# A change to a kernel

A Trainium2 kernel in raw Bass. Each change is traced through the code before it is run; then its result is given, and at the end why.

## The inputs

The reference program's inputs, by name, type and shape:

~~~text
x: float32 [12500, 128]
src: int32 [200000]
dst: int32 [200000]
edge_attr_128: float32 [200000, 128]
edge_attr_13: float32 [200000, 13]
edge_attr_16: float32 [200000, 16]
edge_type_8: int32 [200000]
L0_gnn_W: float32 [128, 128]
L0_gnn_att_src: float32 [128]
L0_gnn_att_dst: float32 [128]
L0_gnn_bias: float32 [128]
L0_gnn_gamma: float32 [128]
L0_gnn_beta: float32 [128]
L1_gnn_W: float32 [128, 128]
L1_gnn_att_src: float32 [4, 32]
L1_gnn_att_dst: float32 [4, 32]
L1_gnn_W_edge: float32 [13, 128]
L1_gnn_att_edge: float32 [4, 32]
L1_gnn_bias: float32 [128]
L1_gnn_ln_gamma: float32 [128]
L1_gnn_ln_beta: float32 [128]
L2_gnn_u: float32 [64, 128]
L2_gnn_W1: float32 [384, 128]
L2_gnn_b1: float32 [128]
L2_gnn_W2: float32 [128, 128]
L2_gnn_b2: float32 [128]
L2_gnn_W3: float32 [128, 128]
L2_gnn_b3: float32 [128]
L3_gnn_W_rel: float32 [8, 128, 128]
L3_gnn_W_self_w: float32 [128, 128]
L3_gnn_W_self_b: float32 [128]
~~~

## The kernel

This version passes the check below. Parts that the changes do not touch are left out, as marked.

~~~python
from typing import Callable
from contextlib import ExitStack
from dataclasses import dataclass
import math
import numpy as np
import concourse.bass as bass
from concourse import mybir
F32 = mybir.dt.float32
I32 = mybir.dt.int32
ALU = mybir.AluOpType
ACT = mybir.ActivationFunctionType
AX = mybir.AxisListType.X
P = 128
D = 128
GC = 16
# ... lines 16 to 32 left out
    def __init__(self, sem, base=0):
        self.sem, self.base = sem, base
    def at(self, n):
        return self.sem, self.base + n
class Steps(Signal):
    n = 0
    def up(self):
        self.n += 1
        return self.n
def build(nc, io, n_nodes, n_edges):
    NJ, EC = padded_sizes(n_nodes, n_edges)
    NP, EP = P * NJ, P * EC
    NG = EC // GC
    CH = chunk_len(EP)
    NCH = EP // CH
    JB = max(d for d in range(1, 8) if NJ % d == 0)
    NK = NJ // JB
# ... lines 50 to 53 left out
    def dram(name, shape, dt=F32):
        return nc.dram_tensor(name, list(shape), dt).ap()
    class Layer:
        def __init__(self, name, heads, edge_terms):
            self.name = name
            self.H, self.C = heads, D // heads
            self.NW = heads * (self.C + 1)
            self.M0 = self.NW
            self.A0 = self.NW + heads
            self.AE = heads if edge_terms else 0
            self.W = self.A0 + self.AE
            self.WN = self.NW + self.AE
            self.table = dram(f"table_{name}", [NP, self.W])
            self.sums = dram(f"sums_{name}", [EP + P, self.W])
            self.dst_logit = dram(f"dst_logit_{name}", [EP + NP, heads])
            self.node_logit = dram(f"node_logit_{name}", [NP, heads])
# ... lines 70 to 75 stand in the diff
    ctx = ExitStack()
    n_buffers = [0]
    shared = {}
    def sem(name):
        return Signal(ctx.enter_context(nc.semaphore(name)))
    def sem_of(kind, total):
        if kind not in shared:
            shared[kind] = [ctx.enter_context(nc.semaphore(kind)), 0]
        signal = Signal(*shared[kind])
        shared[kind][1] += total
        return signal
    def turns(n, depth, slot):
        return (n - slot + depth - 1) // depth
    def buffers(where):
        def sb(name, shape, dt=F32):
            n_buffers[0] += 1
            return where.enter_context(nc.sbuf_tensor(f"{name}_{n_buffers[0]}", list(shape), dt))
        return sb
    sb_kept = buffers(ctx)
    ps = ctx.enter_context(nc.psum_tensor("ps", [P, 8, 512], F32))
# ... lines 96 to 102 stand in the diff
    cut_all = sb_kept("cut_all", [P, 1])
    head_row = sb_kept("head_row", [P, 1], I32)
    sum_row = sb_kept("sum_row", [P, NJ], I32)
    start_row = sb_kept("start_row", [P, NJ], I32)
    has = sb_kept("has", [P, NJ])
    no_edge = sb_kept("no_edge", [P, NJ])
    inv_deg = sb_kept("inv_deg", [P, NJ])
    mean_rs = sb_kept("mean_rs", [P, NJ])
    mean_nb = sb_kept("mean_nb", [P, NJ])
    node_a = sb_kept("node_logit_a", [P, NJ, A.H])
    node_b = sb_kept("node_logit_b", [P, NJ, B.H])
    stats = sb_kept("stats", [P, 2, JB, 6])
    mv = sb_kept("mv", [P, 2, JB, 2])
    std = sb_kept("std", [P, 2, JB])
    until_edges_b = ExitStack()
    sb_edges = buffers(until_edges_b)
    src = sb_edges("src_i", [P, EC], I32)
    cut = sb_edges("cut", [P, EC])
    stage_done = sem("stage_done")
    step = Steps(ctx.enter_context(nc.semaphore("vector_step")))
# ... lines 123 to 125 left out
    def bc(ap, shape):
        return ap.broadcast_to(shape)
    def over_nodes(ap):
        return bc(ap.unsqueeze(1), [P, JB, D])
# ... lines 130 to 135 left out
    def cols(g):
        return slice(g * GC, (g + 1) * GC)
    def groups_of(ap):
        return ap[0:EP, :].rearrange("(p c) w -> p c w", c=EC)
    class Weights:
        def __init__(self, L, sb, w_dram, att_src, att_dst):
# ... lines 142 to 146 left out
            self.loaded = sem_of("layer_weights_loaded", 48)
            self.ready = sem_of("layer_weights_ready", 1)
        def load(self, e):
            L = self.L
            e.dma_start(self.w[:, :, :], self.w_dram.rearrange("k (h c) -> k h c", h=L.H)).then_inc(self.loaded.sem, 16)
            for i, att in enumerate((self.att_src, self.att_dst)):
                e.dma_start(self.att[:, i, :, :].rearrange("p h c -> p (h c)"),
                            att.broadcast_to([P, D])).then_inc(self.loaded.sem, 16)
        def extend(self, e, step):
            L, ext = self.L, self.ext
            e.memset(ext[:, :], 0.0).then_inc(step.sem, 1)
            zeroed = step.up()
            e.wait_ge(*self.loaded.at(48))
            for i in range(2):
                e.tensor_tensor(self.prod[:, i, :, :], self.w[:, :, :], self.att[:, i, :, :],
                                ALU.mult).then_inc(step.sem, 1)
                step.up()
            e.wait_ge(*step.at(zeroed))
            e.tensor_copy(ext[:, 0:L.NW].rearrange("p (h c) -> p h c", h=L.H)[:, :, 0:L.C],
                          self.w[:, :, :]).then_inc(step.sem, 1)
            step.up()
            e.wait_ge(*step.at(step.n - 1))
            e.tensor_reduce(ext[:, L.M0:L.M0 + L.H], self.prod[:, 0, :, :], AX, ALU.add).then_inc(step.sem, 1)
            step.up()
            e.wait_ge(*step.at(step.n))
            e.tensor_reduce(ext[:, L.W:L.W + L.H], self.prod[:, 1, :, :], AX, ALU.add).then_inc(self.ready.sem, 1)
    class Table:
        def __init__(self, L, sb, weights, node_l):
# ... lines 175 to 178 left out
            self.rows = sb("rows", [P, 2, JB, L.W])
            self.varied = sem_of("table_var", NK)
            self.rooted = sem_of("table_root", NK)
            self.scaled = sem_of("table_scale", NK)
            self.normed = sem_of("table_normed", NK)
            self.transposed = sem_of("table_transposed", NK)
            self.turned_v = sem_of("table_turned_vector", NK)
            self.turned_s = sem_of("table_turned_scalar", NK)
            self.projected = sem_of("table_projected", NK)
            self.copied = sem_of("table_copied", NK)
            self.filled = sem_of("table_filled", NK)
            self.stored = [sem_of(f"table_stored{i}", 16 * turns(NK, 2, i)) for i in range(2)]
            self.logits_stored = sem_of("table_logits_stored", 16)
        def v_stats(self, e, k, step):
# ... lines 193 to 195 left out
            for b in range(JB):
                e.bn_stats(stats[:, s, b, :], data[:, b, :]).then_inc(step.sem, 1)
                step.up()
            e.wait_ge(*step.at(step.n))
            for b in range(JB):
                e.bn_aggr(mv[:, s, b, :], stats[:, s, b, :]).then_inc(step.sem, 1)
                step.up()
# ... lines 203 to 207 left out
        def v_scale(self, e, k, step):
# ... lines 209 to 211 left out
            e.wait_ge(*step.at(step.up()))
# ... lines 213 to 223 left out
        def t_turn(self, e, k):
# ... lines 225 to 228 left out
            for b in range(JB):
                i = e.transpose(ps[:, b // 4, (b % 4) * P:(b % 4 + 1) * P], self.hn[:, k % 2, b, :], ident[:, :])
            i.then_inc(self.transposed.sem, 1)
        def v_turn(self, e, k):
# ... lines 233 to 236 left out
            e.tensor_copy(self.hT[:, k % 2, 0:n * P], ps[:, 0, 0:n * P]).then_inc(self.turned_v.sem, 1)
        def s_turn(self, e, k):
# ... lines 239 to 242 left out
            e.activation(self.hT[:, k % 2, i * P:(i + n) * P], ps[:, 1, 0:n * P], ACT.Copy).then_inc(self.turned_s.sem, 1)
        def t_project(self, e, k):
# ... lines 245 to 251 left out
            for b in range(JB):
                i = e.matmul(ps[:, 2 + b // 3, (b % 3) * WX:(b % 3 + 1) * WX],
                             self.hT[:, k % 2, b * P:(b + 1) * P], self.weights.ext[:, :], start=True, stop=True)
            i.then_inc(self.projected.sem, 1)
        def s_copy(self, e, k):
            L, WX = self.L, self.WX
            e.wait_ge(*self.projected.at(k + 1))
            if k >= 2:
                e.wait_ge(*self.stored[k % 2].at(16 * (k // 2)))
            for i in range(0, JB, 3):
                n = min(3, JB - i)
                at = ps[:, 2 + i // 3, 0:n * WX].rearrange("p (n w) -> p n w", w=WX)
                e.activation(self.rows[:, k % 2, i:i + n, :], at[:, :, 0:L.W], ACT.Copy)
                done = e.activation(self.node_l[:, k * JB + i:k * JB + i + n, :], at[:, :, L.W:WX], ACT.Copy)
            done.then_inc(self.copied.sem, 1)
        def v_fill(self, e, k):
            L = self.L
            one = self.rows[:, k % 2, :, 0:L.NW].rearrange("p j (h c) -> p j h c", h=L.H)[:, :, :, L.C]
            e.wait_ge(*self.copied.at(k + 1))
            e.memset(one, 1.0).then_inc(self.filled.sem, 1)
        def q_store(self, e, k):
            e.wait_ge(*self.filled.at(k + 1))
            e.dma_start(self.L.table.rearrange("(p j) w -> p j w", j=NJ)[:, span(k), :],
                        self.rows[:, k % 2, :, :]).then_inc(self.stored[k % 2].sem, 16)
        def q_logits(self, e):
            e.wait_ge(*self.copied.at(NK))
            e.dma_start(self.L.node_logit.rearrange("(p j) h -> p j h", j=NJ),
                        self.node_l[:, :, :]).then_inc(self.logits_stored.sem, 16)
        def q_end(self, e):
            for i in range(2):
                e.wait_ge(*self.stored[i].at(16 * ((NK - i + 1) // 2)))
            e.wait_ge(*self.logits_stored.at(16))
    def graph_stage(local):
        sb = buffers(local)
        dst = sb("dst_i", [P, EC], I32)
        typ = sb("typ_i", [P, EC], I32)
        dst_f = sb("dst_f", [P, EC])
        last_i = sb("last_i", [P, NCH], I32)
        last_f = sb("last_f", [P, NCH])
        zero = sb("zero", [P, EC])
        tmp_e = sb("tmp_e", [P, EC])
        prev_i = sb("prev_i", [P, 1], I32)
        prev_f = sb("prev_f", [P, 1])
        iot = sb("iot", [P, NJ + 1], I32)
        level = sb("threshold", [P, NJ + 1])
        col_i = sb("col_i", [P, P], I32)
# ... lines 298 to 303 stand in the diff
        NPIECE = 2 * JB
        piece = sb("piece", [P, NPIECE, CH])
        fine = sb("fine", [P, 2, CH])
        quotient = sb("quotient", [P, NJ], I32)
        s1, s2, s3, s4, s5, s6 = [sb(f"s{i}", [P, NJ]) for i in range(1, 7)]
# ... lines 309 to 319 stand in the diff
        zero_stored = sem("zero_stored")
        counted_off = sem("iotas")
        piece_known = sem("piece_known")
        piece_fetched = [sem(f"piece_fetched{i}") for i in range(2)]
        piece_counted = sem("piece_counted")
        start_known = sem("start_known")
        scattered = sem("scattered_a")
        N_ZERO = 16 * (A.H + B.H)
        def levels(k):
            return range(k * JB + (k > 0), (k + 1) * JB + 1)
        def sync(e):
            e.dma_start(dst[:, :], io["dst"]).then_inc(dst_loaded.sem, 16)
            e.wait_ge(*dst_floated.at(1))
            e.dma_start(dst_float.rearrange("a b -> (a b)").rearrange("(p c) -> p c", c=EC),
                        dst_f[:, :]).then_inc(float_stored.sem, 16)
            weights.load(e)
            for i in range(NK // 2):
                two = slice(2 * i * JB, 2 * (i + 1) * JB)
                e.dma_start(x[:, two, :], io["x"][:, two, :]).then_inc(x_loaded[i].sem, 16)
            e.wait_ge(*zeroed.at(1))
            for L in (A, B):
                flat = L.dst_logit[0:EP, :].rearrange("(p c) h -> p (c h)", c=EC)
                for h in range(L.H):
                    e.dma_start(flat[:, h * EC:(h + 1) * EC], zero[:, :]).then_inc(zero_stored.sem, 16)
# ... lines 344 to 349 stand in the diff
        def scalar(e):
            e.dma_start(last_i[:, :], io["dst_last"][0:1, :].broadcast_to([P, NCH])).then_inc(ends_loaded.sem, 16)
            e.dma_start(src[:, :], io["src"]).then_inc(edges_loaded.sem, 16)
            e.dma_start(typ[:, :], io["edge_type"]).then_inc(edges_loaded.sem, 16)
            e.dma_start(prev_i[:, :], io["dst_prev"]).then_inc(prev_loaded.sem, 16)
            for i in range(NK + 3):
                if inside(i - 3):
                    table.s_copy(e, i - 3)
                if inside(i - 2):
                    table.s_turn(e, i - 2)
                if inside(i - 1):
# ... lines 361 to 363 left out
        def gpsimd(e):
            e.iota(iot[:, :], [[1, NJ + 1]], base=-1, channel_multiplier=NJ).then_inc(counted_off.sem, 1)
            e.iota(col_i[:, :], [[1, P]], base=0, channel_multiplier=-1).then_inc(counted_off.sem, 1)
            e.iota(own_i[:, :], [[0, 1]], base=0, channel_multiplier=EC).then_inc(counted_off.sem, 1)
            e.wait_ge(*float_stored.at(16))
            for i in range(NK + 7):
                if inside(i - 7):
# ... lines 371 to 375 left out
                    for j in range(k * JB, (k + 1) * JB):
                        e.indirect_dma_start(
                            out=A.dst_logit, out_offset=bass.IndirectOffsetOnAxis(ap=start_row[:, j:j + 1], axis=0),
                            in_=node_a[:, j, :], in_offset=None).then_inc(scattered.sem, 16)
                if inside(i):
                    e.wait_ge(*piece_known.at(i + 1))
                    for j in levels(i):
                        if j >= NPIECE:
                            e.wait_ge(*piece_counted.at(j - NPIECE + 1))
                        e.indirect_dma_start(
                            out=piece[:, j % NPIECE, :], out_offset=None, in_=dst_float,
                            in_offset=bass.IndirectOffsetOnAxis(ap=q_i[:, j:j + 1], axis=0)
                        ).then_inc(piece_fetched[i % 2].sem, 16)
            e.wait_ge(*scattered.at(16 * NJ))
        def vector(e):
            def then(i):
                i.then_inc(step.sem, 1)
                return step.up()
            def coarse(k):
                js = levels(k)
                for n, j in enumerate(js):
# ... lines 397 to 427 left out
            def edge_places():
                then(e.memset(keep[:, 0:1], 0.0))
                t = then(e.tensor_tensor(keep[:, 1:EC], dst_f[:, 1:EC], dst_f[:, 0:EC - 1], ALU.is_equal))
                yield
                e.wait_ge(*step.at(t))
                then(e.tensor_scalar(cut[:, :], keep[:, :], BIG, -BIG, ALU.mult, ALU.add))
                yield
                e.wait_ge(*prev_loaded.at(16))
                t = then(e.tensor_copy(prev_f[:, :], prev_i[:, :]))
                e.wait_ge(*step.at(t))
                t = then(e.tensor_tensor(keep_all[:, :], prev_f[:, :], dst_f[:, EC - 1:EC], ALU.is_equal))
# ... lines 439 to 441 left out
                t = then(e.tensor_scalar(tmp_e[:, :], dst_f[:, :], dst_f[:, 0:1], None, ALU.is_equal, ALU.add,
                                         accum_out=hc[:, :]))
                e.wait_ge(*step.at(t))
                t = then(e.scalar_tensor_tensor(hc[:, :], hc[:, :], -1.0, own_f[:, :], ALU.add, ALU.add))
                e.wait_ge(*step.at(t))
                then(e.tensor_copy(head_row[:, :], hc[:, :]))
                then(e.tensor_copy(dst_first[:, :], dst[:, 0:1]))
                yield
                e.wait_ge(*edges_loaded.at(32))
                then(e.tensor_copy(tmp_e[:, :], src[:, :]))
                e.wait_ge(*zero_stored.at(N_ZERO))
                t = then(e.tensor_copy(zero[:, :], typ[:, :]))
                yield
                e.wait_ge(*step.at(t))
# ... lines 456 to 462 stand in the diff
            weights.extend(e, step)
            e.memset(zero[:, :], 0.0).then_inc(zeroed.sem, 1)
            then(e.memset(ones[:, :], 1.0))
            e.wait_ge(*counted_off.at(3))
            then(e.tensor_scalar(ident[:, :], col_i[:, :], 0.0, None, ALU.is_equal))
            then(e.tensor_copy(own_f[:, :], own_i[:, :]))
            then(e.tensor_copy(level[:, :], iot[:, :]))
            e.wait_ge(*ends_loaded.at(16))
            t = then(e.tensor_copy(last_f[:, :], last_i[:, :]))
            e.wait_ge(*step.at(t))
            places = edge_places()
            for i in range(NK + 7):
# ... lines 475 to 481 left out
                if inside(i - 3):
                    e.wait_ge(*x_loaded[(i - 3) // 2].at(16))
# ... lines 484 to 490 left out
            start, end = cnt[:, 0:NJ], cnt[:, 1:NJ + 1]
# ... lines 492 to 496 left out
            t = then(e.tensor_scalar(s2[:, :], s1[:, :], 1.0 / EC, None, ALU.mult))
# ... lines 498 to 504 left out
            t = then(e.scalar_tensor_tensor(s3[:, :], s2[:, :], float(-EC), s1[:, :], ALU.mult, ALU.add))
            e.wait_ge(*step.at(t))
            then(e.tensor_scalar(s6[:, :], s3[:, :], float(EC), None, ALU.is_ge))
# ... lines 508 to 513 left out
            t = then(e.tensor_scalar(s3[:, :], s2[:, :], float(EC), None, ALU.mult))
# ... lines 515 to 534 left out
    class Expand:
        def __init__(self, L, dst_l):
            self.L, self.dst_l = L, dst_l
            self.loaded = sem_of("dst_logits_loaded", 16)
            self.first = sem_of("first_logit", 16)
        def q_load(self, e):
            e.dma_start(self.dst_l[:, :, :], self.L.dst_logit[0:EP, :].rearrange("(p c) h -> p c h", c=EC)
                        ).then_inc(self.loaded.sem, 16)
        def p_first(self, e):
            e.wait_ge(*self.loaded.at(16))
            e.indirect_dma_start(
                out=self.dst_l[:, 0, :], out_offset=None, in_=self.L.node_logit,
                in_offset=bass.IndirectOffsetOnAxis(ap=dst_first[:, 0:1], axis=0)).then_inc(self.first.sem, 16)
        def v_spread(self, e):
            e.wait_ge(*self.first.at(16))
            for h in range(self.L.H):
                e.tensor_tensor_scan(self.dst_l[:, :, h], keep[:, :], self.dst_l[:, :, h], 0.0, ALU.mult, ALU.add)
    def expand_a_stage(dst_l, proj, we, att_e):
# ... lines 553 to 555 left out
        def sync(e):
            expand.q_load(e)
            e.dma_start(we[:, :, :, :].rearrange("p k h c -> p (k h c)"),
                        io["b_w_edge"].rearrange("k d -> (k d)").unsqueeze(0).broadcast_to([P, EF * D])
                        ).then_inc(loaded.sem, 16)
            e.dma_start(att_e[:, :, :].rearrange("p h c -> p (h c)"),
                        io["b_att_edge"].rearrange("h c -> (h c)").unsqueeze(0).broadcast_to([P, D])
                        ).then_inc(loaded.sem, 16)
        def vector(e):
            e.wait_ge(*loaded.at(32))
            e.tensor_tensor(we[:, :, :, :], we[:, :, :, :], bc(att_e[:, :, :].unsqueeze(1), [P, EF, B.H, B.C]),
# ... lines 567 to 574 left out
    class Crossing:
        def __init__(self, name, sb, sums, W, tail, L=None):
# ... lines 577 to 595 left out
            self.head_fetched = sem_of(f"{kind}_head_fetched", 16)
            self.row_stored = sem_of(f"{kind}_row_stored", 16)
            self.for_tensor = sem_of(f"{kind}_for_tensor", turns_of)
            self.by_tensor = sem_of(f"{kind}_by_tensor", turns_of)
            self.for_exp = sem_of(f"{kind}_for_exp", turns_of - 2)
            self.by_exp = sem_of(f"{kind}_by_exp", turns_of - 2)
            self.row_ready = sem_of(f"{kind}_row_ready", 1)
        def p_head(self, e):
            e.indirect_dma_start(out=self.head[:, :], out_offset=None, in_=self.sums[0:EP, :],
                                 in_offset=bass.IndirectOffsetOnAxis(ap=head_row[:, 0:1], axis=0)
# ... lines 606 to 614 left out
        def tensor(self, e):
            n = 0
            if self.L:
                H = self.L.H
                e.wait_ge(*self.for_tensor.at(1))
                e.transpose(ps[0:H, 0, P:2 * P], self.mcut[:, :], ident[:, :])
                e.transpose(ps[0:H, 0, 0:P], self.tail[:, self.L.M0:self.L.M0 + H], ident[:, :]
                            ).then_inc(self.by_tensor.sem, 1)
                e.wait_ge(*self.for_tensor.at(2))
                e.transpose(ps[:, 1, 0:H], self.run[:, 1:P + 1], ident[0:H, 0:H])
                e.transpose(ps[:, 1, H:2 * H], self.run[:, 0:P], ident[0:H, 0:H]).then_inc(self.by_tensor.sem, 1)
                n = 2
            e.wait_ge(*self.for_tensor.at(n + 1))
            for i, a, w in self.parts:
                e.transpose(ps[0:w, 2, i * P:(i + 1) * P], self.xs[:, a:a + w], ident[:, :])
                done = e.transpose(ps[0:w, 3, i * P:(i + 1) * P], self.ys[:, a:a + w], ident[:, :])
            done.then_inc(self.by_tensor.sem, 1)
            e.wait_ge(*self.for_tensor.at(n + 2))
            for i, a, w in self.parts:
                done = e.transpose(ps[:, 4, a:a + w], self.cT[0:w, i, 0:P], ident[0:w, 0:w])
            done.then_inc(self.by_tensor.sem, 1)
        def vector(self, e):
            L, W, WN = self.L, self.W, self.WN
            head, xs, ys, cT, tail = self.head, self.xs, self.ys, self.cT, self.tail
            def then(i):
                i.then_inc(step.sem, 1)
                return step.up()
            then(e.memset(cT[:, :, 0:1], 0.0))
            n = 0
            if L:
# ... lines 645 to 650 left out
                e.tensor_copy(mcut[:, :], bc(cut_all[:, :], [P, H])).then_inc(self.for_tensor.sem, 1)
                e.wait_ge(*self.by_tensor.at(1))
                t = then(e.tensor_copy(mrow[:, :], ps[0:H, 0, 0:2 * P]))
# ... lines 654 to 657 left out
                t = then(e.tensor_copy(m[:, :], ps[:, 1, 0:2 * H]))
# ... lines 659 to 663 left out
                if L.AE:
                    then(e.tensor_copy(xs[:, L.NW:WN], tail[:, L.A0:L.W]))
                    then(e.tensor_copy(ys[:, L.NW:WN], bc(keep_all[:, :], [P, L.AE])))
                e.wait_ge(*self.by_exp.at(1))
                then(e.tensor_tensor(heads(xs[:, 0:L.NW]), heads(tail[:, 0:L.NW]),
                                     bc(ex[:, 0:H].unsqueeze(2), wide), ALU.mult))
                e.tensor_copy(heads(ys[:, 0:L.NW]), bc(ex[:, H:2 * H].unsqueeze(2), wide)
                              ).then_inc(self.for_tensor.sem, 1)
                n = 2
            else:
                then(e.tensor_copy(xs[:, :], tail))
                e.tensor_copy(ys[:, :], bc(keep_all[:, :], [P, D])).then_inc(self.for_tensor.sem, 1)
            e.wait_ge(*self.by_tensor.at(n + 1))
            for i, a, w in self.parts:
                then(e.tensor_copy(self.xT[0:w, i, :], ps[0:w, 2, i * P:(i + 1) * P]))
                t = then(e.tensor_copy(self.yT[0:w, i, :], ps[0:w, 3, i * P:(i + 1) * P]))
# ... lines 680 to 685 left out
            if L:
# ... lines 687 to 691 left out
                if L.AE:
                    then(e.tensor_tensor(head[:, L.A0:L.W], head[:, L.A0:L.W], ps[:, 4, L.NW:WN], ALU.add))
                e.wait_ge(*self.by_exp.at(2))
                then(e.tensor_tensor(heads(head[:, 0:L.NW]), heads(head[:, 0:L.NW]),
                                     bc(ex[:, 0:H].unsqueeze(2), wide), ALU.mult))
                t = then(e.tensor_tensor(heads(xs[:, 0:L.NW]), heads(ps[:, 4, 0:L.NW]),
                                         bc(ex[:, H:2 * H].unsqueeze(2), wide), ALU.mult))
# ... lines 699 to 702 left out
            else:
                e.wait_ge(*self.by_tensor.at(n + 2))
                e.tensor_tensor(head[:, :], head[:, :], ps[:, 4, 0:D], ALU.add).then_inc(self.row_ready.sem, 1)
    def attention_edges(L, sb, dst_l, edge_logit, attr=None, feat_dram=None, proj=None):
        H, C, NW, name = L.H, L.C, L.NW, L.name
        NS = 6 if attr is None else 5
        AHEAD = NS - 2
        NA = 4
        rows = sb("edge_rows", [P, NS, GC, L.W])
# ... lines 712 to 715 left out
        gathered = [sem_of(f"edges_gathered{i}", 16 * GC * turns(NG, NS, i)) for i in range(NS)]
        stored = [sem_of(f"edges_stored{i}", 16 * turns(NG, NS, i)) for i in range(NS)]
        exped = sem_of("edges_exped", NG)
        for_exp = sem_of("edges_for_exp", NG)
        summed = sem_of("edges_summed", NG)
        crossing = Crossing(f"cross_{name}", sb, L.sums, L.W, rows[:, (NG - 1) % NS, GC - 1, :], L)
        if H == 1:
            weighted = sem(f"edges_{name}_weighted")
        if attr is not None:
# ... lines 725 to 728 left out
            crossing_attr = Crossing("cross_attr", sb, sums_attr, D, attrs[:, (NG - 1) % NA, GC - 1, :])
# ... lines 730 to 734 left out
        def gpsimd(e):
            for g in range(NG):
                s = g % NS
                if g >= NS:
                    e.wait_ge(*stored[s].at(16 * (g // NS)))
                if g >= NS - 1:
                    e.wait_ge(*summed.at(g - NS + 2))
                for c in range(GC):
                    e.indirect_dma_start(
                        out=rows[:, s, c, :], out_offset=None, in_=L.table,
                        in_offset=bass.IndirectOffsetOnAxis(ap=src[:, g * GC + c:g * GC + c + 1], axis=0)
                    ).then_inc(gathered[s].sem, 16)
            for g in range(NG - NS, NG):
                e.wait_ge(*stored[g % NS].at(16 * (g // NS + 1)))
            crossing.p_head(e)
            if attr is not None:
                for g in range(NG - NA, NG):
                    e.wait_ge(*attr_stored[g % NA].at(16 * (g // NA + 1)))
                crossing_attr.p_head(e)
        def sync(e):
            def load(g):
                if attr is not None:
                    if g >= NA:
                        e.wait_ge(*attr_stored[g % NA].at(16 * (g // NA)))
                    if g >= NA - 1:
                        e.wait_ge(*attr_summed.at(g - NA + 2))
                    e.dma_start(attrs[:, g % NA, :, :], attr[:, cols(g), :]).then_inc(attr_loaded[g % NA].sem, 16)
                if feat_dram is not None:
                    if g >= 2:
                        e.wait_ge(*feats_used.at(g - 1))
                    e.dma_start(feats[:, g % 2, :, :], feat_dram[:, cols(g), :]).then_inc(feats_loaded[g % 2].sem, 16)
            for g in range(2):
                load(g)
            for g in range(NG):
                if g + 2 < NG:
                    load(g + 2)
                e.wait_ge(*summed.at(g + 1))
                e.dma_start(groups_of(L.sums)[:, cols(g), :], rows[:, g % NS, :, :]).then_inc(stored[g % NS].sem, 16)
# ... lines 773 to 776 left out
            for g in range(NG - NS, NG):
                e.wait_ge(*stored[g % NS].at(16 * (g // NS + 1)))
# ... lines 779 to 796 left out
        def vector(e):
            def then(i):
                i.then_inc(step.sem, 1)
                return step.up()
            def logits(g):
                s, b = g % NS, g % 2
                R = rows[:, s, :, :]
                e.wait_ge(*gathered[s].at(16 * GC * (g // NS + 1)))
# ... lines 805 to 839 left out
                e.tensor_tensor(wd[:, b, GC:2 * GC, :], wd[:, b, GC:2 * GC, :],
                                bc(cut[:, cols(g)].unsqueeze(2), [P, GC, H]), ALU.add).then_inc(for_exp.sem, 1)
                yield
                then(e.tensor_copy(R[:, :, L.M0:L.M0 + H], run[:, b, 1:GC + 1, :]))
                if feat_dram is not None:
# ... lines 845 to 850 left out
                    e.tensor_reduce(edge_logit[:, cols(g), :], prod[:, :, :, :], AX, ALU.add).then_inc(feats_used.sem, 1)
            def running_sums(g):
# ... lines 853 to 861 left out
                for c in range(GC):
# ... lines 863 to 867 left out
                    if c == 0:
                        e.wait_ge(*summed.at(g))
# ... lines 870 to 885 left out
                    else:
                        i.then_inc(summed.sem, 1)
                    yield
                    if attr is not None:
                        at = attrs[:, g % NA, c, :]
                        before = attrs[:, g % NA, c - 1, :] if c else attrs[:, (g - 1) % NA, GC - 1, :]
# ... lines 892 to 910 left out
            e.wait_ge(*summed.at(NG))
            crossing.vector(e)
            if attr is not None:
                e.wait_ge(*attr_summed.at(NG))
                e.wait_ge(*crossing.row_ready.at(1))
# ... lines 916 to 921 left out
    class NodeSums:
        def __init__(self, name, sb, sums, W, depth=2):
            self.sums, self.depth = sums, depth
            self.buf = sb(name, [P, depth, JB, W])
            self.fetched = [sem_of(f"{name}_fetched{i}", 16 * JB * turns(NK, depth, i)) for i in range(depth)]
        def p_fetch(self, e, k):
            for b in range(JB):
                j = k * JB + b
                e.indirect_dma_start(out=self.buf[:, k % self.depth, b, :], out_offset=None, in_=self.sums,
                                     in_offset=bass.IndirectOffsetOnAxis(ap=sum_row[:, j:j + 1], axis=0)
# ... lines 932 to 934 left out
    class AttentionNodes:
        def __init__(self, L, sb, node_l, out_of):
# ... lines 937 to 944 left out
            self.own_loaded = [sem_of(f"own_loaded{i}", 16 * turns(NK, 2, i)) for i in range(2)]
            self.for_exp = sem_of("self_for_exp", NK)
            self.exped = sem_of("self_exped", NK)
            self.joined = sem_of("joined", NK)
# ... lines 949 to 958 left out
            def then(i):
                i.then_inc(step.sem, 1)
                return step.up()
# ... lines 962 to 985 left out
        def v_join(self, e, k, step):
            def then(i):
                i.then_inc(step.sem, 1)
                return step.up()
# ... lines 990 to 1008 left out
            e.tensor_tensor(self.out_of(k).rearrange("p j (h c) -> p j h c", h=H), a[:, :, :, 0:C],
                            bc(den.unsqueeze(3), [P, JB, H, C]), ALU.mult).then_inc(self.joined.sem, 1)
    def rows_valid(j):
        return (n_nodes - j + NJ - 1) // NJ
    def nodes_a_stage(local):
        sb = buffers(local)
# ... lines 1015 to 1062 left out
        def gpsimd(e):
            for k in range(NK):
                nodes.p_fetch(e, k)
            for k in range(NK):
                e.wait_ge(*table.copied.at(k + 1))
                for j in range(k * JB, (k + 1) * JB):
                    e.indirect_dma_start(
                        out=B.dst_logit, out_offset=bass.IndirectOffsetOnAxis(ap=start_row[:, j:j + 1], axis=0),
                        in_=node_b[:, j, :], in_offset=None).then_inc(scattered.sem, 16)
            e.wait_ge(*scattered.at(16 * NJ))
        def vector(e):
            def then(i):
                i.then_inc(step.sem, 1)
                return step.up()
# ... lines 1077 to 1096 left out
            e.tensor_scalar(scale[:, :], ps[:, 1, 0:D], 1.0 / n_nodes, EPS, ALU.mult, ALU.add).then_inc(for_root.sem, 1)
# ... lines 1098 to 1141 left out
    class Norm:
# ... lines 1143 to 1165 left out
        def v_scale(self, e, k, step):
# ... lines 1167 to 1171 left out
            e.wait_ge(*step.at(step.up()))
# ... lines 1173 to 1181 left out
    def nodes_b_stage(local, own_part):
        sb = buffers(local)
# ... lines 1184 to 1195 left out
        NSR = 3
        rel = sb("rel", [P, NSR, NREL, D])
        rel_stored = [sem(f"rel_stored{i}") for i in range(NSR)]
# ... lines 1199 to 1222 left out
        def sync(e):
            for i, name in enumerate(("b_bias", "b_gamma", "b_beta", "c_b3")):
                e.dma_start(par[:, i, :], io[name].broadcast_to([P, D])).then_inc(bars_loaded.sem, 16)
            for i in range(N_STEP):
                if inside(i):
                    nodes.q_own(e, i)
                if inside(i - 14):
                    for j in range((i - 14) * JB, (i - 13) * JB):
                        e.wait_ge(*rel_copied_s.at(j + 1))
                        e.wait_ge(*rel_copied_v.at(j + 1))
                        e.dma_start(table_rel.rearrange("(p j r) d -> p j (r d)", j=NJ, r=NREL)[:, j, :],
                                    rel[:, j % NSR, :, :].rearrange("p r d -> p (r d)")
                                    ).then_inc(rel_stored[j % NSR].sem, 16)
            for i in range(NSR):
                e.wait_ge(*rel_stored[i].at(16 * ((NJ - i + NSR - 1) // NSR)))
        def gpsimd(e):
            for i in range(NK + 8):
                if inside(i - 7):
# ... lines 1241 to 1243 left out
                    e.tensor_tensor(at, at, bc(has[:, span(k)].unsqueeze(2), [P, JB, D]), ALU.mult
# ... lines 1245 to 1261 left out
        def scalar(e):
# ... lines 1263 to 1271 left out
            def turn(k, transposed, turned, out, bank):
                i, n = HALVES[1]
                e.wait_ge(*transposed.at(k + 1))
                e.activation(out[:, i * P:(i + n) * P], ps[:, bank, 0:n * P], ACT.Copy).then_inc(turned.sem, 1)
            def relu(k, product, hidden, out, bank, bias):
                e.wait_ge(*product.at(k + 1))
                for h, (i, n) in enumerate(HALVES):
                    done = e.activation(out[:, i * P:(i + n) * P], ps[:, bank + h, 0:n * P], ACT.Relu, bias=bias)
                done.then_inc(hidden.sem, 1)
            def relation(k, b):
                j = k * JB + b
                e.wait_ge(*rel_product.at(j + 1))
                if j >= NSR:
                    e.wait_ge(*rel_stored[j % NSR].at(16 * (j // NSR)))
                half = NREL // 2
                e.activation(rel[:, j % NSR, 0:half, :].rearrange("p r d -> p (r d)"),
                             ps[:, 4 + 2 * (j % 2), 0:half * D], ACT.Copy).then_inc(rel_copied_s.sem, 1)
# ... lines 1289 to 1296 left out
            for i in range(N_STEP):
# ... lines 1298 to 1301 left out
                if inside(i - 13):
                    turn(i - 13, h3_transposed, h3_turned_s, h3_chunk(i - 13), 1)
# ... lines 1304 to 1315 left out
                if inside(i - 8):
                    turn(i - 8, at_transposed, at_turned_s, aT, 1)
# ... lines 1318 to 1341 left out
                if inside(i - 7):
                    turn(i - 7, h2_transposed, h2_turned_s, hT2[:, (i - 7) % 2, :], 3)
        def vector(e):
            def then(i):
                i.then_inc(step.sem, 1)
                return step.up()
            def turn(k, transposed, turned, out, bank):
                n = HALVES[0][1]
                e.wait_ge(*transposed.at(k + 1))
                e.tensor_copy(out[:, 0:n * P], ps[:, bank, 0:n * P]).then_inc(turned.sem, 1)
            def relation(k, b):
                j, half = k * JB + b, NREL // 2
                e.wait_ge(*rel_product.at(j + 1))
                if j >= NSR:
                    e.wait_ge(*rel_stored[j % NSR].at(16 * (j // NSR)))
                e.tensor_copy(rel[:, j % NSR, half:NREL, :].rearrange("p r d -> p (r d)"),
                              ps[:, 5 + 2 * (j % 2), 0:half * D]).then_inc(rel_copied_v.sem, 1)
            def add_product(k):
                e.wait_ge(*product_3.at(k + 1))
                e.wait_ge(*x_biased.at(k + 1))
                for h, (i, n) in enumerate(HALVES):
                    at = x[:, k * JB + i:k * JB + i + n, :].rearrange("p j d -> p (j d)")
                    done = e.tensor_tensor(at, at, ps[:, 2 + h, 0:n * P], ALU.add)
# ... lines 1365 to 1387 left out
            e.tensor_tensor(b12[:, 2:3], b12[:, 0:1], ps[:, 0, 0:1], ALU.add).then_inc(bias_1.sem, 1)
            for i in range(N_STEP):
                if inside(i - 12):
                    norm3.v_scale(e, i - 12, step)
                if inside(i - 13):
                    turn(i - 13, h3_transposed, h3_turned_v, h3_chunk(i - 13), 0)
# ... lines 1394 to 1399 left out
                if inside(i - 8):
                    turn(i - 8, at_transposed, at_turned_v, aT, 0)
# ... lines 1402 to 1424 left out
                if inside(i - 7):
                    turn(i - 7, h2_transposed, h2_turned_v, hT2[:, (i - 7) % 2, :], 2)
        def tensor(e):
            def turn(bank, data):
                for h, (i, n) in enumerate(HALVES):
                    for m in range(n):
                        done = e.transpose(ps[:, bank + h, m * P:(m + 1) * P], data[:, i + m, :], ident[:, :])
                return done
            def product(bank, weights):
                for h, (i, n) in enumerate(HALVES):
                    for m, (w, data) in enumerate(weights):
                        done = e.matmul(ps[:, bank + h, 0:n * P], w, data[:, i * P:(i + n) * P], start=(m == 0),
                                        stop=(m == len(weights) - 1))
                return done
            def relation(k, b):
# ... lines 1440 to 1446 left out
                for h in range(2):
                    done = e.matmul(ps[:, 4 + 2 * (j % 2) + h, 0:half * D], own_part[:, j, :],
# ... lines 1449 to 1469 left out
            e.matmul(ps[:, 0, 0:1], w1[:, 2, :], u0[:, :], start=True, stop=True).then_inc(u_product.sem, 1)
            e.wait_ge(*bias_1.at(1))
            for i in range(N_STEP):
                if inside(i - 13):
                    e.wait_ge(*norm3.normed.at(i - 12))
                    free_low(i - 13, i - 10, i - 8)
                    turn(0, hn3[:, :, :]).then_inc(h3_transposed.sem, 1)
                if inside(i - 14):
                    relation(i - 14, 0)
                if inside(i - 11):
                    e.wait_ge(*hidden_2.at(i - 10))
                    free_high(i - 11, i - 9, i - 7)
                    for h, (a, n) in enumerate(HALVES):
                        for m in range(n):
                            done = e.matmul(ps[:, 2 + h, m * P:(m + 1) * P], mid2[:, (a + m) * P:(a + m + 1) * P],
# ... lines 1485 to 1500 left out
                if inside(i - 8):
# ... lines 1502 to 1505 left out
                        e.wait_ge(*product_1.at(k))
                    turn(0, attr.buf[:, k % 2, :, :]).then_inc(at_transposed.sem, 1)
                if inside(i - 7):
                    k = i - 7
                    e.wait_ge(*norm2.normed.at(k + 1))
                    free_high(i - 10, i - 8, i - 7)
                    turn(2, hn2[:, k % 2, :, :]).then_inc(h2_transposed.sem, 1)
                for b in range(3, JB):
                    if inside(i - 14):
                        relation(i - 14, b)
# ... lines 1516 to 1554 stand in the diff
            e.dma_start(b_self[:, :], io["d_self_b"].broadcast_to([P, D])).then_inc(self_loaded.sem, 16)
        def tensor(e):
            e.wait_ge(*self_loaded.at(32))
            for i, j0 in enumerate(own_blocks):
                if i >= 2:
                    e.wait_ge(*own_added.at(i - 1))
                for j in range(j0, min(j0 + 4, NJ)):
                    done = e.matmul(ps[:, 6 + i % 2, (j - j0) * P:(j - j0 + 1) * P], own_part[:, j, :], w_self[:, :],
                                    start=True, stop=True)
# ... lines 1564 to 1603 stand in the diff
                    e.wait_ge(*out_stored[k % 3].at(16 * (k // 3)))
                sums.p_fetch(e, k)
        def vector(e):
            def then(i):
                i.then_inc(step.sem, 1)
                return step.up()
            for k in range(NK):
                r = sums.buf[:, k % 3, :, :]
                sums.wait(e, k)
                t = then(e.tensor_tensor(r, r, bc(inv_deg[:, span(k)].unsqueeze(2), [P, JB, D]), ALU.mult))
                e.wait_ge(*step.at(t))
                t = then(e.tensor_tensor(r, r, chunk(own_part, k), ALU.add))
                e.wait_ge(*step.at(t))
                e.scalar_tensor_tensor(r, r, 0.0, chunk(x, k), ALU.max, ALU.add).then_inc(out_ready.sem, 1)
        def sync(e):
            for k in range(NK):
                e.wait_ge(*out_ready.at(k + 1))
                e.dma_start(chunk(io["out"].rearrange("(p j) d -> p j d", j=NJ), k), sums.buf[:, k % 3, :, :]
                            ).then_inc(out_stored[k % 3].sem, 16)
            for i in range(3):
                e.wait_ge(*out_stored[i].at(16 * ((NK - i + 2) // 3)))
        return Programs(sync, nothing, gpsimd, vector, nothing)
    with ctx:
        with ExitStack() as local:
            graph = graph_stage(local)
        edge_logit = sb_edges("edge_logit", [P, EC, B.H])
        with ExitStack() as local:
            sb = buffers(local)
            dst_l = sb("dst_logit", [P, EC, A.H])
# ... lines 1633 to 1639 left out
        with ExitStack() as local:
            sb = buffers(local)
            dst_l = sb("dst_logit", [P, EC, B.H])
# ... lines 1643 to 1645 left out
        own_part = sb_kept("own_part", [P, NJ, D])
        with ExitStack() as local:
            nodes_b = nodes_b_stage(local, own_part)
        with ExitStack() as local:
            edges_rel = edges_rel_stage(local, own_part)
        with ExitStack() as local:
            nodes_rel = nodes_rel_stage(local, own_part)
# ... lines 1653 to 1748 left out
def kernel(**inputs):
# ... lines 1750 to 1755 left out
    def padded(v, rows, fill=0):
        return np.concatenate([v, np.full((rows - v.shape[0],) + v.shape[1:], fill, v.dtype)])
# ... lines 1758 to 1803 left out
~~~

## The check

Each version is built for the chip and then run in the instruction-level simulator with its race detector on. The run must end, and the outputs must be finite and agree with the reference within bounds. A version can fail by a data race, a semaphore race, a deadlock, NaN or inf, wrong values, a read of memory that it has not written, or a refusal by the build. The simulator fills memory that was never written with NaN and refuses most reads of bytes that still belong to an earlier tile. The race detector takes semaphore waits and drains, with what follows from them, as order. Queue order serves between TensorE's matmuls and transposes, except in the row-tile case below; on another engine it does not order a compute instruction's write after an earlier compute instruction's read, whatever the distance. It also counts as data races, when nothing orders them, two engines on one PSUM bank and 32-partition quadrant, reads included; two matmuls from different row tiles of one tiling mode into one bank and quadrant; and two Pool instructions in which different Q7 cores both read or both write the same 16 partitions, the cores being counted from each operand's start partition. A wait on an engine's compute instruction covers its earlier compute instructions. Most reads of SBUF or PSUM bytes last written under another tensor's name are refused, padding included.

## Change 1, to the kernel above

~~~diff
--- before.py
+++ after.py
@@ -70,6 +70,7 @@
     A = Layer("a", 1, False)
     B = Layer("b", io["b_att_src"].shape[0], True)
     sums_attr = dram("sums_attr", [EP + P, D])
+    rel_rows = dram("rel_rows", [P, EC], I32)
     table_rel = dram("table_rel", [NP * NREL, D])
     sums_rel = dram("sums_rel", [EP + P, D])
     dst_float = dram("dst_float", [NCH, CH])
@@ -96,7 +97,6 @@
     x = sb_kept("x", [P, NJ, D])
     ident = sb_kept("ident", [P, P])
     ones = sb_kept("ones", [P, P])
-    rel_row = sb_kept("rel_row", [P, EC], I32)
     dst_first = sb_kept("dst_first", [P, 1], I32)
     keep = sb_kept("keep", [P, EC])
     keep_all = sb_kept("keep_all", [P, 1])
@@ -298,6 +298,7 @@
         own_i = sb("own_i", [P, 1], I32)
         own_f = sb("own_f", [P, 1])
         junk = sb("junk", [P, 2, NCH])
+        rel_row = sb("rel_row", [P, EC], I32)
         q = sb("piece_of", [P, NJ + 1])
         q_i = sb("q_i", [P, NJ + 1], I32)
         cnt = sb("cnt", [P, NJ + 1])
@@ -309,11 +310,13 @@
         hc = sb("head_count", [P, 1])
         weights = Weights(A, sb, io["a_w"], io["a_att_src"], io["a_att_dst"])
         table = Table(A, sb, weights, node_a)
-        dst_loaded = sem("dst_loaded")
-        ends_loaded = sem("ends_loaded")
+        dst_loaded = sem_of("data_loaded0", 16)
+        ends_loaded = sem_of("data_loaded1", 16)
         edges_loaded = sem("edges_loaded")
-        prev_loaded = sem("prev_loaded")
-        x_loaded = [sem(f"x_loaded{i}") for i in range(NK // 2)]
+        prev_loaded = sem_of("data_loaded2", 16)
+        x_loaded = [sem_of(f"x_chunk_loaded{i}", 16) for i in range(NK // 2)]
+        rel_known = sem("rel_known")
+        rel_stored = sem_of("data_loaded3", 16)
         dst_floated = sem("dst_floated")
         float_stored = sem("float_stored")
         zeroed = sem("zeroed")
@@ -344,6 +347,9 @@
             for k in range(NK):
                 table.q_store(e, k)
             table.q_logits(e)
+            e.wait_ge(*rel_known.at(1))
+            e.dma_start(rel_rows, rel_row[:, :]).then_inc(rel_stored.sem, 16)
+            e.wait_ge(*rel_stored.at(16))
             e.wait_ge(*float_stored.at(16))
             e.wait_ge(*zero_stored.at(N_ZERO))
             table.q_end(e)
@@ -456,7 +462,7 @@
                 t = then(e.scalar_tensor_tensor(tmp_e[:, :], tmp_e[:, :], float(NREL), zero[:, :], ALU.mult, ALU.add))
                 yield
                 e.wait_ge(*step.at(t))
-                then(e.tensor_copy(rel_row[:, :], tmp_e[:, :]))
+                e.tensor_copy(rel_row[:, :], tmp_e[:, :]).then_inc(rel_known.sem, 1)
                 yield
             e.wait_ge(*dst_loaded.at(16))
             e.tensor_copy(dst_f[:, :], dst[:, :]).then_inc(dst_floated.sem, 1)
@@ -1516,39 +1522,57 @@
         return Programs(sync, scalar, gpsimd, vector, tensor)
     def edges_rel_stage(local, own_part):
         sb = buffers(local)
-        NS = 6
+        NS = max(d for d in range(1, 8) if NG % d == 0)
+        TURN = NS * GC
         rows = sb("edge_rows", [P, NS, GC, D])
+        index = sb("rel_index", [P, NS, GC], I32)
         w_self = sb("w_self", [P, D])
         b_self = sb("b_self", [P, D])
         gathered = [sem_of(f"edges_gathered{i}", 16 * GC * turns(NG, NS, i)) for i in range(NS)]
         stored = [sem_of(f"edges_stored{i}", 16 * turns(NG, NS, i)) for i in range(NS)]
-        self_loaded = sem("self_loaded")
-        own_product = sem("own_product")
-        own_added = sem("own_added")
-        summed = sem_of("edges_summed", NG)
-        crossing = Crossing("cross_rel", sb, sums_rel, D, rows[:, (NG - 1) % NS, GC - 1, :])
+        index_loaded = [sem_of(f"x_chunk_loaded{i}", 16 * turns(NG, NS, i)) for i in range(NS)]
+        self_loaded = sem_of("data_loaded0", 32)
+        own_product = sem_of("data_loaded1", len(range(0, NJ, 4)))
+        own_added = sem_of("data_loaded2", len(range(0, NJ, 4)))
+        summed = sem_of("edges_summed", EC)
+        crossing = Crossing("cross_rel", sb, sums_rel, D, rows[:, NS - 1, GC - 1, :])
         own_blocks = list(range(0, NJ, 4))
+        all_turns = NG // NS
         def gpsimd(e):
-            for g in range(NG):
-                s = g % NS
-                if g >= NS:
-                    e.wait_ge(*stored[s].at(16 * (g // NS)))
-                if g >= NS - 1:
-                    e.wait_ge(*summed.at(g - NS + 2))
-                for c in range(GC):
-                    e.indirect_dma_start(
-                        out=rows[:, s, c, :], out_offset=None, in_=table_rel,
-                        in_offset=bass.IndirectOffsetOnAxis(ap=rel_row[:, g * GC + c:g * GC + c + 1], axis=0)
-                    ).then_inc(gathered[s].sem, 16)
-            for g in range(NG - NS, NG):
-                e.wait_ge(*stored[g % NS].at(16 * (g // NS + 1)))
+            def turn(t, i, later):
+                for s in range(NS):
+                    e.wait_ge(*index_loaded[s].at(t * 16 + 16))
+                    if later:
+                        e.wait_ge(*stored[s].at(t * 16))
+                        e.wait_ge(*summed.at(i + ((s - NS + 1) * GC + 1)))
+                    for c in range(GC):
+                        e.indirect_dma_start(
+                            out=rows[:, s, c, :], out_offset=None, in_=table_rel,
+                            in_offset=bass.IndirectOffsetOnAxis(ap=index[:, s, c:c + 1], axis=0)
+                        ).then_inc(gathered[s].sem, 16)
+            turn(0, 0, False)
+            with e.Fori(1, all_turns) as t:
+                turn(t, t * TURN, True)
+            for s in range(NS):
+                e.wait_ge(*stored[s].at(16 * all_turns))
             crossing.p_head(e)
         def sync(e):
-            for g in range(NG):
-                e.wait_ge(*summed.at(g + 1))
-                e.dma_start(groups_of(sums_rel)[:, cols(g), :], rows[:, g % NS, :, :]).then_inc(stored[g % NS].sem, 16)
-            for g in range(NG - NS, NG):
-                e.wait_ge(*stored[g % NS].at(16 * (g // NS + 1)))
+            def load(i, s):
+                e.dma_start(index[:, s, :], rel_rows[:, bass.ds(i + s * GC, GC)]).then_inc(index_loaded[s].sem, 16)
+            def turn(i, more):
+                for s in range(NS):
+                    e.wait_ge(*summed.at(i + (s + 1) * GC))
+                    e.dma_start(groups_of(sums_rel)[:, bass.ds(i + s * GC, GC), :], rows[:, s, :, :]
+                                ).then_inc(stored[s].sem, 16)
+                    if more:
+                        load(i + TURN, s)
+            for s in range(NS):
+                load(0, s)
+            with e.Fori(0, all_turns - 1) as t:
+                turn(t * TURN, True)
+            turn(EC - TURN, False)
+            for s in range(NS):
+                e.wait_ge(*stored[s].at(16 * all_turns))
             crossing.q_row(e)
         def scalar(e):
             e.dma_start(w_self[:, :], io["d_self_wT"]).then_inc(self_loaded.sem, 16)
@@ -1564,40 +1588,37 @@
                 done.then_inc(own_product.sem, 1)
             crossing.tensor(e)
         def vector(e):
+            e.memset(rows[:, NS - 1, GC - 1, :], 0.0).then_inc(step.sem, 1)
+            zeroed = step.up()
             e.wait_ge(*self_loaded.at(32))
-            for g in range(NG):
-                s = g % NS
-                if g < len(own_blocks):
-                    j0 = own_blocks[g]
-                    n = min(4, NJ - j0)
-                    e.wait_ge(*own_product.at(g + 1))
-                    e.tensor_tensor(own_part[:, j0:j0 + n, :],
-                                    ps[:, 6 + g % 2, 0:n * P].rearrange("p (n d) -> p n d", d=D),
-                                    bc(b_self[:, :].unsqueeze(1), [P, n, D]), ALU.add).then_inc(own_added.sem, 1)
-                e.wait_ge(*gathered[s].at(16 * GC * (g // NS + 1)))
-                for c in range(GC):
-                    if g == 0 and c == 0:
-                        continue
-                    before = rows[:, s, c - 1, :] if c else rows[:, (g - 1) % NS, GC - 1, :]
-                    if c == 0:
-                        e.wait_ge(*summed.at(g))
-                    elif g or c > 1:
-                        e.wait_ge(*step.at(step.n))
-                    i = e.scalar_tensor_tensor(rows[:, s, c, :], before, keep[:, g * GC + c:g * GC + c + 1],
-                                               rows[:, s, c, :], ALU.mult, ALU.add)
-                    if c < GC - 1:
-                        i.then_inc(step.sem, 1)
-                        step.up()
-                    else:
-                        i.then_inc(summed.sem, 1)
-            e.wait_ge(*summed.at(NG))
+            for g, j0 in enumerate(own_blocks):
+                n = min(4, NJ - j0)
+                e.wait_ge(*own_product.at(g + 1))
+                e.tensor_tensor(own_part[:, j0:j0 + n, :],
+                                ps[:, 6 + g % 2, 0:n * P].rearrange("p (n d) -> p n d", d=D),
+                                bc(b_self[:, :].unsqueeze(1), [P, n, D]), ALU.add).then_inc(own_added.sem, 1)
+            e.wait_ge(*step.at(zeroed))
+            def turn(t, i, first):
+                for s in range(NS):
+                    e.wait_ge(*gathered[s].at(t * (16 * GC) + 16 * GC))
+                    for c in range(GC):
+                        n = s * GC + c
+                        before = rows[:, s, c - 1, :] if c else rows[:, (s - 1) % NS, GC - 1, :]
+                        if n or not first:
+                            e.wait_ge(*summed.at(i + n))
+                        e.scalar_tensor_tensor(rows[:, s, c, :], before, keep[:, bass.ds(i + n, 1)], rows[:, s, c, :],
+                                               ALU.mult, ALU.add).then_inc(summed.sem, 1)
+            turn(0, 0, True)
+            with e.Fori(1, all_turns) as t:
+                turn(t, t * TURN, False)
+            e.wait_ge(*summed.at(EC))
             crossing.vector(e)
         return Programs(sync, scalar, gpsimd, vector, tensor)
     def nodes_rel_stage(local, own_part):
         sb = buffers(local)
         sums = NodeSums("node_sums", sb, sums_rel, D, 3)
         out_ready = sem("out_ready")
-        out_stored = [sem(f"out_stored{i}") for i in range(3)]
+        out_stored = [sem_of(f"edges_stored{i}", 16 * turns(NK, 3, i)) for i in range(3)]
         def gpsimd(e):
             for k in range(NK):
                 if k >= 3:
~~~

### Trace

1. The diff, hunk by hunk.
- `rel_rows` [P, EC] I32 is a new DRAM tensor.
- The kept SBUF tile `rel_row` goes away, and a tile of that name returns inside `graph_stage`, freed with it.
- `dst_loaded`, `ends_loaded`, `prev_loaded`, `x_loaded` and `rel_stored` become shared kinds `data_loaded0..3` and `x_chunk_loaded{i}`; `rel_known` is new.
- Graph sync stores `rel_row` to `rel_rows` and waits for it.
- The vector copy into `rel_row` increments `rel_known` in place of `step`.
- `edges_rel_stage` gets `NS` as a divisor of NG, an `index` tile, four re-based semaphores, `summed` counted per column (total EC), and runtime loops on gpsimd, sync and vector; the self-product additions move ahead of the sums; a memset of `rows[:, NS-1, GC-1, :]` is added.
- `out_stored` uses the kinds `edges_stored{i}`.

2. The vector copy. Before, `then(e.tensor_copy(rel_row...))` raised `step`; now it raises only `rel_known`. `then` both increments and calls `step.up()`, and both are gone together, so the Python count and the semaphore stay equal. The copy reads `tmp_e` after `e.wait_ge(*step.at(t))`. Does a later write to `tmp_e` or `zero` rely on a step wait that covered this copy? It is the generator's last yield, and the printed code shows no later writer of `tmp_e`. The next stage reuses the freed graph memory; sync waits `rel_known` at 1 and then `rel_stored` at 16 before its program ends, so both the copy and its store are ordered with the stage's end. How stages are joined is left out.

3. The order in graph sync: `q_store` for all k, `q_logits`, then `rel_known`. The vector produces `rel_row` from `places`, needing `edges_loaded` (scalar queue), and `zero_stored` at N_ZERO, issued by sync before `q_store`. No cycle arises, because the vector never waits for `rel_stored`.

4. Shared kinds: base arithmetic. `sem_of` gives the current total as base and adds the declared total. `data_loaded0`: base 0 with 16, one DMA on `dst_loaded`. Then `self_loaded` base 16 or more with 32, two DMAs of 16: equal. `data_loaded1`: `ends_loaded` one DMA of 16; `own_product` adds one per block, `len(range(0, NJ, 4))`: equal. `data_loaded2`: `prev_loaded` one DMA; `own_added` one per block. `data_loaded3`: one DMA. Each matches.
Could `attr_loaded[g % NA]`, with NA = 4, share `data_loaded{i}` in left-out lines? Its declaration is out of sight; kinds named with four indices suggest it, but if it uses `sem_of`, bases accumulate by declaration order. Stages are declared graph first, so the base order follows execution order.

5. `x_chunk_loaded{i}` exists for i in range(NK // 2), 16 each; `index_loaded` takes i in range(NS) with `16 * turns(NG, NS, i)`. If NK // 2 is under NS, new ones are created at base 0. Increments: `load(0, s)` once, and one per trip of the sync loop, `all_turns - 1` trips, total `all_turns` = NG/NS. turns(NG, NS, i) = (NG - i + NS - 1)//NS = NG/NS for i < NS when NS divides NG. Equal. `x_loaded` waits for 16 on DMAs issued in the first stage; waits by the vector cover i-3 from 0 to NK-1, index up to (NK-1)//2. With NK even it is NK//2 - 1, as before.

6. `edges_gathered{i}` and `edges_stored{i}`: other stages use NS = 6 and 5; here NS can be up to 7, so `edges_stored6` would be fresh at base 0. `out_stored` declares turns(NK, 3, i) for i in 0..2; its waits are `16 * ((NK - i + 2) // 3)`, the same formula. NS could be below 3, but `sem_of` creates the kind if missing. `nodes_rel_stage` is declared after `edges_rel_stage`, so the base is the running total after that stage. Equal.
`edges_summed`: previously NG in total, now EC; increments: one per column, EC in all, provided turns cover NG/NS * NS * GC = EC. Yes.

7. The semaphore range. `summed` reaches base + EC, with base 2·NG. `gathered` reaches 16·GC·turns per stage, over three stages, 256 per group: EC/GC groups. The same order of size as before except when NS is small. The printed code gives no semaphore limit.

8. Waits with register values. `stored[s].at(t * 16)` gives `base + t*16`, where `self.base + n` is int + expression; `stored[s]` with t≥1. `Signal.at` is plain addition, so int.__add__ falls to the expression's reflected add. Is the reflected form supported? `bass.ds(i + s * GC, GC)` uses expression + int. `summed.at(i + n)` is `base + (i + n)`. Nothing printed shows whether reflected add exists; a snapped value is described as an expression that lowers to register operations. This remains a small unknown.
The odd spelling `i + ((s - NS + 1) * GC + 1)` yields a negative constant for s < NS-1.

9. Run the gather loop, with NS = 5, GC = 16, TURN = 80, say. Turn 0: each slot s waits `index_loaded[s]` at 16, then 16 gathers. No wait on stored. Turn t=1, s=0: index at 32, `stored[0]` at 16, `summed` at 80 + (−4·16 + 1) = 17. Why 17: slot 0's last column (15) is read as `before` of slot 1's column 0, which is sum number 17. So slot 0 may be overwritten. s=4: `summed` at 81, which is turn 1's first sum, reading slot 4 column 15. That sum needs `gathered[0]` at two turns, issued already at s=0. No cycle. For the previous turn's last slot: `stored[4]` at 16 needs summed 80, then sync store. Fine.
If NS = 1 then s=0: `summed` at i+1, and that sum needs `gathered[0]` of this very turn, which waits: a deadlock. NG would need no divisor from 2 to 7. `padded_sizes` is left out; the passing `JB` uses the same form, and `NG - NS` loops say nothing on divisibility. This is a dependence on an unseen line.

10. The index reload. Sync turn 0, s: waits `summed` at (s+1)·16, stores rows, loads `index[:, s, :]` for turn 1. Are the turn-0 gathers, which read `index[:, s, c]`, ordered before it? Summed at (s+1)·16 follows the vector's `gathered[s]` wait for all 16 gathers complete, so the reads are done. Closed by `e.wait_ge(*gathered[s].at(t * (16 * GC) + 16 * GC))`.
Columns: load(i+TURN, s) reads rel_rows at t·TURN + TURN + s·GC; last trip t = all_turns−2 gives EC − TURN + s·GC: in range. `turn(EC - TURN, False)` finishes.
Does the load of index s in flight share its semaphore with another load of s? Load t+1 is issued only after the gathers of t, which waited for load t. Closed.

11. The store semaphore. Store t+1 of slot s requires summed from turn t+1, which follows gathers that waited `stored[s]` at 16(t+1). One in flight. Likewise `gathered[s]`: the next turn's increments wait on `stored[s]`, issued after summed, after the vector's gathered wait. The gpsimd wait values are exact.

12. The vector sums. Memset of `rows[:, NS-1, GC-1, :]` races with gpsimd's turn-0 gather into the same bytes? Gather in turn(0): s = NS−1, c = GC−1 writes `rows[:, NS-1, GC-1, :]`, waiting only `index_loaded[NS-1]` at 16. The vector raises `step` for the memset and no other engine waits for it. Index loading comes from sync, which does not wait for the vector. So memset and gather write the same [P, D] bytes with no order between them.

13. Does anything else order them? The memset is the vector's first instruction, while the gather comes after an index DMA and many other gathers, so it is late in time, but that is not an order. The reader is sum number 1: `before = rows[:, (s - 1) % NS, GC - 1, :]` at s=0, c=0, with `first` true. It reads slot NS−1 column 15 at i+n = 0, needing only `gathered[0]` at 256. The gather into slot NS−1 in turn 0 can be in flight while this sum reads it: `later` is False, so no `summed` wait. That is a second unordered pair, write against read, in the same bytes. Values would still be harmless, since `keep[:, 0:1]` is memset to 0.0 and either finite value times 0 is 0.
Turn 0's wait for `stored` and `summed` is skipped, so neither pair has a closing line.

14. Remaining places. The wait for `summed` at i+n is each time on the previous sum, so the chain is ordered. The additions over `own_blocks` moved ahead use banks 6 and 7, with tensor waiting `own_added` at i−1: consistent. `keep[:, bass.ds(i + n, 1)]` as a pointer scalar at a runtime offset on the vector is plausible; nothing printed refuses it. Crossing's tail is slot NS−1 column GC−1, the last column since NS divides NG.
Space: `rel_row` leaves the kept part and `index` is small.

15. Weighing. The build has small doubts (register expressions, NS). The certain fault is structural: the memset and the first sum's read against the turn-0 gather of column GC−1 in slot NS−1, with no semaphore path from vector to gpsimd in turn 0. The detector goes by order and not by time, so the forecast is a data race on `rows`.

Verdict before the run: it fails with a data race (chance of passing: 6 in 100).

### Result

The version failed with a data race.

~~~text
RaceCondition: Single-core race (core 0)
WRITE(edge_rows_162) without proper synchronization with prior op READ(edge_rows_162) which is DVE instruction #11307, but this WRITE is only synchronized with DVE instructions through #11280. The current op is SDMA packets on SWDGE queue 0 (qPoolDynamic) engines 0,1,2,3,4,5,6,7,8,9,10,11,12,13,14,15 (#3841 on engine 0).
Prior Instruction I-40809 : DVE TensorScalarPtr wait:S[edges_gathered0]>=9728 out=[dt.float32@edge_rows_162_set:[[14336, 128], [1, 128]]] in=[dt.float32@edge_rows_162_set+14208:[[14336, 128], [1, 128]], dt.float32@keep_5_set:[[1568, 128], [1, 1]], dt.float32@edge_rows_162_set:[[14336, 128], [1, 128]]] op0=AluOpType.mult reverse0=False op1=AluOpType.add reverse1=False apply_transpose=False is_tensor_scalar_addr=False is_scalar_tensor_tensor=True is_tensor_tensor_scan=False negate_second_output=False  update:S[edges_summed]++1
Current Instruction I-17804 :  PL DMACopy out=[dt.float32@edge_rows_162_set+14208:[[14336, 128], [1, 128]]] in=[dt.float32@table_rel_set:[[128, 100352], [1, 128]], dt.int32@rel_index_163_set+111:[[112, 128], [1, 1]], R[Pool_last_index_17802]] queue=qPoolDynamic mode=Copy oob_is_err=True cce_op=AluOpType.bypass single_packet=False ant_dge_precooked=False  update:S[edges_gathered6]+=16
~~~

## Trying a fix

Step 13 found it: I-40809, the first sum, reads `edge_rows_162_set+14208`, which is `rows[:, 6, 15, :]`, and turn 0's gather I-17804 overwrites it unordered. Step 12's memset is likewise unordered. The first sum must leave that slot alone and still raise `summed`; the memset then has no purpose.

~~~diff
--- before.py
+++ after.py
@@ -1589,6 +1589,4 @@
             crossing.tensor(e)
         def vector(e):
-            e.memset(rows[:, NS - 1, GC - 1, :], 0.0).then_inc(step.sem, 1)
-            zeroed = step.up()
             e.wait_ge(*self_loaded.at(32))
             for g, j0 in enumerate(own_blocks):
@@ -1598,5 +1596,4 @@
                                 ps[:, 6 + g % 2, 0:n * P].rearrange("p (n d) -> p n d", d=D),
                                 bc(b_self[:, :].unsqueeze(1), [P, n, D]), ALU.add).then_inc(own_added.sem, 1)
-            e.wait_ge(*step.at(zeroed))
             def turn(t, i, first):
                 for s in range(NS):
@@ -1605,4 +1602,6 @@
                         n = s * GC + c
                         before = rows[:, s, c - 1, :] if c else rows[:, (s - 1) % NS, GC - 1, :]
+                        if first and n == 0:
+                            before = rows[:, s, c, :]
                         if n or not first:
                             e.wait_ge(*summed.at(i + n))
~~~

The first sum now reads only slot 0, after `gathered[0]`; with `keep[:, 0:1]` at 0.0 it leaves the gathered row as it is. It still raises `summed`, so the total stays EC. Removing the memset takes away its increment and its `step.up()` together. Later turns keep their `summed` waits, so their reads stay ordered. The remaining risk is a fault in the loops or the last stage that this early stop hid. Chance of passing: 82 in 100.

The patched version passed the check.

The run confirms that the whole version now passes; it was not run on a chip. The patch cures the fault: the first sum reads its own gathered row, and the memset, a write with no order against the same gather, is gone. No wait is added on gpsimd, and the loops and the per-column count stay.

## Why change 1 failed

The deciding rule is the check's: between a vector instruction and a DMA only waits and drains, with what follows from them, count as order, and `if later:` skips the `summed` wait in turn 0. Before the change, `if g == 0 and c == 0: continue` left the first sum out, so no sum read a slot through a wrapped index ahead of its first fill, and no memset was needed.

On a chip the reported pair is harmless by the code: `keep[:, 0:1]` is 0.0, so any finite `before` contributes 0. The unordered memset could erase a gathered row if it landed last; not run.

The trace in hindsight. Step 13 decided it, naming the exact pair of the message. Step 12's pair, the memset against the same gather, is not named there; it was unordered too by the printed lines, and the patched version removes the memset.

The result settles several doubts. NS is 7, so the NS = 1 deadlock of step 9 does not arise; that step's 5 was an assumed value. The failing run built and reached the race, so the register expressions of step 8 and the `bass.ds` scalar of step 14 are accepted, and the patched version completes with them. The wait of 9728 on `edges_gathered0` is 256·(17+20) from the two earlier stages plus 256 for turn 0, which agrees with the declared totals behind step 6. Steps 2, 4 and 9 leaned on left-out lines for the stage joining, `attr_loaded` and `padded_sizes`. Step 1 lists `rel_stored` among the semaphores that became shared kinds; the diff shows it as new.

To carry over. When a ring of buffers is rolled into a loop with a peeled first turn that skips the reuse waits, check whether that turn reads or presets a slot ahead of the slot's first fill, for example through a wrapped index such as `(s - 1) % NS`, and whether that fill is ordered after the access, directly or through other waits.
